# A change to a kernel

A Trainium2 kernel in raw Bass. Each change is traced through the code before it is run; then its result is given, and at the end why.

## The inputs

From the reference program:

~~~python
kernel_name = 'mk_adaln_d2_jaxref_r4_f5cc38'
~~~

The reference program's inputs, by name, type and shape:

~~~text
L0_attn_x: float32 [2, 2048, 256]
L0_attn_ln0_w: float32 [256]
L0_attn_ln0_b: float32 [256]
L0_attn_ln1_w: float32 [256]
L0_attn_ln1_b: float32 [256]
L0_attn_ln2_w: float32 [256]
L0_attn_ln2_b: float32 [256]
L0_attn_time_decay: float32 [256]
L0_attn_time_first: float32 [256]
L0_attn_tmk: float32 [256]
L0_attn_tmv: float32 [256]
L0_attn_tmr: float32 [256]
L0_attn_Wk: float32 [256, 256]
L0_attn_Wv: float32 [256, 256]
L0_attn_Wr: float32 [256, 256]
L0_attn_Wo: float32 [256, 256]
L0_attn_cmk: float32 [256]
L0_attn_cmr: float32 [256]
L0_attn_Wfk: float32 [1024, 256]
L0_attn_Wfr: float32 [256, 256]
L0_attn_Wfv: float32 [256, 1024]
L0_ffn_w1: float32 [1024, 256]
L0_ffn_b1: float32 [1024]
L0_ffn_w2: float32 [256, 1024]
L0_ffn_b2: float32 [256]
L0_c: float32 [2, 256]
L0_wmod: float32 [256, 1536]
L1_attn_wq: float32 [256, 256]
L1_attn_bq: float32 [256]
L1_attn_wk: float32 [256, 256]
L1_attn_bk: float32 [256]
L1_attn_wv: float32 [256, 256]
L1_attn_bv: float32 [256]
L1_attn_wo: float32 [256, 256]
L1_attn_bo: float32 [256]
L1_ffn_gamma_light: float32 [256]
L1_ffn_wq_light: float32 [256, 512]
L1_ffn_wkv_light: float32 [256, 1024]
L1_ffn_wo_light: float32 [512, 256]
L1_ffn_q_routing_token: float32 [256]
L1_ffn_kv_routing_token: float32 [256]
L1_ffn_gamma_heavy: float32 [256]
L1_ffn_wq_heavy: float32 [256, 512]
L1_ffn_wkv_heavy: float32 [1024, 256]
L1_ffn_wo_heavy: float32 [512, 256]
L1_c: float32 [2, 256]
L1_wmod: float32 [256, 1536]
~~~

## The kernel

This version passes the check below. Parts that the changes do not touch are left out, as marked.

~~~python
import math
from contextlib import ExitStack
import numpy as np
import concourse.bass as bass
from concourse import mybir
F32 = mybir.dt.float32
BF16 = mybir.dt.bfloat16
I32 = mybir.dt.int32
ALU = mybir.AluOpType
ACT = mybir.ActivationFunctionType
AX = mybir.AxisListType
P = 128
B = 2
T = 2048
D = 256
KD = D // P
NT = B * T // P
TT = T // P
CH = 512
# ... lines 20 to 29 left out
class Room:
# ... lines 31 to 40 left out
    def sb(self, name, shape, dt=F32):
        return self.stack.enter_context(self.nc.sbuf_tensor(f"{self.name}_{name}", shape, dt))
    def ps(self, name, shape, dt=F32):
        return self.stack.enter_context(self.nc.psum_tensor(f"{self.name}_{name}", shape, dt))
    def sem(self, name):
        self.sems.append(self.nc.alloc_semaphore(name=f"{self.name}_{name}"))
        return self.sems[-1]
class Early(Room):
# ... lines 49 to 57 left out
        for n, (_, source) in self.sources.items():
            sp.dma_start(self.at[n][:], source).then_inc(self.loaded, 16)
    def wait(self, eng):
        eng.wait_ge(self.loaded, 16 * len(self.sources))
def blocks(w):
    return w.rearrange("(k p) n -> p k n", p=P)
class Chain:
    def __init__(self, eng, sem):
        self.eng, self.sem = eng, sem
    def link(self, ins):
        ins.then_inc(self.sem, 1)
        self.eng.wait_ge(self.sem, 1)
        self.eng.sem_inc(self.sem, -1)
def sweep(eng, step):
    step(None, (0, 0), None)
    step((0, 0), (0, 1), None)
    with eng.Fori(0, NC - 1) as i:
        step((i, 1), (i + 1, 0), (i, 0))
        step((i + 1, 0), (i + 1, 1), (i, 1))
    step((NC - 1, 1), None, (NC - 1, 0))
    step(None, None, (NC - 1, 1))
# ... lines 79 to 82 left out
class Norm:
# ... lines 84 to 99 left out
    def stats_at(self, dve, chain, s, x, at):
        for j in range(CT):
            last = dve.bn_stats(self.st[:, s, j], flat(x[:, bass.ds(at + j, 1)]))
# ... lines 103 to 107 left out
    def apply_at(self, dve, chain, s, out, x, at):
# ... lines 109 to 111 left out
        for j in range(CT):
            last = dve.tensor_scalar(out[:, j:j + 1], x[:, bass.ds(at + j, 1)], self.mv[:, s, j, 0:1],
                                     self.rs[:, s, j:j + 1], ALU.subtract, ALU.mult)
        return last
    def scaled(self, dve, chain, s, out, src, scale, shift):
        for j in range(CT):
            last = dve.scalar_tensor_tensor(out(j), src(j), self.mv[:, s, j, 0:1], scale, ALU.subtract, ALU.mult)
# ... lines 119 to 122 left out
        for j in range(CT):
            last = dve.scalar_tensor_tensor(out(j), out(j), self.rs[:, s, j:j + 1], shift, ALU.mult, ALU.add)
# ... lines 125 to 129 left out
    def apply(self, dve, chain, s, out, src):
# ... lines 131 to 133 left out
        for j in range(CT):
            last = dve.tensor_scalar(out[:, j], src[:, j], self.mv[:, s, j, 0:1], self.rs[:, s, j:j + 1],
                                     ALU.subtract, ALU.mult)
# ... lines 137 to 142 left out
def phase_norms(kit, S, soon):
    nc, ins = kit.nc, kit.ins
    cols = S["cols"]
    x0, hT, rows, ident = S["x0"], S["hT"], S["rows"], S["ident"]
    with Room(nc, "nrm") as r:
# ... lines 148 to 152 left out
        pT = r.ps("pT", [P, B, KD, CH])
# ... lines 154 to 160 left out
        pR = r.ps("pR", [P, 3, 512])
        pC = r.ps("pC", [P, 32])
# ... lines 163 to 170 left out
        with nc.Block() as block:
            @block.sync
            def _(sp):
# ... lines 174 to 185 left out
                with sp.Fori(1, NC) as i:
                    for s in range(B):
                        sp.wait_ge(x_used, 1)
                        sp.sem_inc(x_used, -1)
                        sp.dma_start(xin[:, s], x_d[s, bass.ds(i, 1)].rearrange("a p j d -> p (a j) d")).then_inc(x_in[s], 16)
# ... lines 191 to 193 left out
            def _(pool):
                pool.memset(hT[:, :, :, 0:1], 0.0).then_inc(zeroed, 1)
            @block.vector
            def _(dve):
# ... lines 198 to 201 left out
                with dve.Fori(0, NC) as i:
                    c = Chain(dve, steps)
# ... lines 204 to 212 left out
                    for s in range(B):
                        dve.wait_ge(loads, 64)
                        c.link(norm.scaled(dve, c, s, lambda j: flat(x0[:, bass.ds(i * CT + s * TT + j, 1)]),
# ... lines 216 to 229 left out
                dve.tensor_scalar(gate_a[:], gate_a[:], -1.0, None, ALU.add)
# ... lines 231 to 266 left out
            def _(act):
# ... lines 268 to 290 left out
                def second_layer():
                    modulation(1)
                    act.wait_ge(loads, 64)
                    act.wait_ge(cols_done, 2)
                    pc = pC[:, 0:16].rearrange("p (l m k b) -> p l m k b", l=2, m=2, k=2)
                    act.activation(cols[:, :, 0], pc[:, :, 0], ACT.Copy)
                    act.activation(cols[:, :, 1], pc[:, :, 1], ACT.Identity, bias=ones[:, 0:1])
                def chunk(i, beside=None):
                    for n in range(3):
                        for s in range(B):
                            norm.root(act, s)
                    if beside:
                        beside()
                    for s in range(B):
                        act.wait_ge(turned, 1)
                        act.sem_inc(turned, -1)
                        for h in range(KD):
                            last = act.activation(hT[:, h, s, bass.ds(i * CH + 1, CH)], pT[:, s, h], ACT.Identity,
                                                  scale=lncol[:, 0, h:h + 1], bias=lncol[:, 1, h:h + 1])
                            if h == 0:
                                last.then_inc(n3_free, 1)
                        last.then_inc(h_ready, 1)
                chunk(0, second_layer)
                with act.Fori(1, NC) as i:
                    chunk(i)
def phase_wkv(kit, S, early):
    nc, ins = kit.nc, kit.ins
    hT, yT = S["hT"], S["hT"]
# ... lines 319 to 327 stand in the diff
        aa = r.sb("aa", [P, B, KD, CH + 1])
        bb = r.sb("bb", [P, B, KD, CH + 1])
# ... lines 330 to 336 stand in the diff
        def halves(t):
            return t.rearrange("p h n -> p (h n)")
        with nc.Block() as block:
            @block.scalar
# ... lines 341 to 347 stand in the diff
                        act.wait_ge(ex_ready, 1)
                        act.sem_inc(ex_ready, -1)
                        ee = ex[:, s].rearrange("p a h n -> p (a h n)")
                        act.preload_act_table_set("natural_log_exp_and_others")
                        act.activation(ee, ee, ACT.Exp).then_inc(e_ready, 1)
                    if before:
                        s = before[1]
                        act.wait_ge(den_ready, 1)
                        act.sem_inc(den_ready, -1)
                        act.activation(ex[:, s, 3], ex[:, s, 1], ACT.Ln).then_inc(ln_done, 1)
                        act.wait_ge(ln_done, 1)
                        act.sem_inc(ln_done, -1)
                        act.activation(ex[:, s, 3], ex[:, s, 3], ACT.Exp, scale=-1.0).then_inc(inv_ready, 1)
                    if following:
                        s = following[1]
                        act.wait_ge(y_ready, 1)
                        act.sem_inc(y_ready, -1)
# ... lines 365 to 415 stand in the diff
                        s = now[1]
                        dve.wait_ge(kv_ready, 1)
                        dve.sem_inc(kv_ready, -1)
                        k_t, v_t = kv[:, s, 0], kv[:, s, 1]
                        cur, old = pp[:, s, :, 1:CH + 1], pp[:, s, :, 0:CH]
                        for h in range(KD):
                            last = dve.tensor_tensor_scan(pp[:, s, h, 1:CH + 1], uw[:, 1, h:h + 1].broadcast_to([P, CH]),
                                                          kv[:, s, 0, h], pp[:, s, h, 0:1], ALU.add, ALU.max)
                        c.link(last)
                        for h in range(KD):
                            dve.scalar_tensor_tensor(ex[:, s, 0, h], pp[:, s, h, 0:CH], uw[:, 1, h:h + 1],
                                                     pp[:, s, h, 1:CH + 1], ALU.add, ALU.subtract)
                            last = dve.scalar_tensor_tensor(pm[:, h], kv[:, s, 0, h], uw[:, 0, h:h + 1],
                                                            pp[:, s, h, 0:CH], ALU.add, ALU.max)
                        c.link(last)
                        dve.tensor_tensor(ex[:, s, 1], k_t, cur, ALU.subtract)
                        dve.tensor_tensor(ex[:, s, 2], old, pm[:], ALU.subtract)
                        for h in range(KD):
                            last = dve.scalar_tensor_tensor(ex[:, s, 3, h], kv[:, s, 0, h], uw[:, 0, h:h + 1],
                                                            pm[:, h], ALU.add, ALU.subtract)
                        last.then_inc(ex_ready, 1)
                    if before:
                        i, s = before
                        dve.wait_ge(e_ready, 1)
                        dve.sem_inc(e_ready, -1)
                        k_v, v_t, num = kv[:, s, 0], kv[:, s, 1], ex[:, s, 0]
                        c.link(dve.tensor_tensor(k_v, ex[:, s, 1], v_t, ALU.mult))
                        for h in range(KD):
                            dve.tensor_tensor_scan(aa[:, s, h, 1:CH + 1], ex[:, s, 0, h], kv[:, s, 0, h],
                                                   aa[:, s, h, 0:1], ALU.mult, ALU.add)
                            last = dve.tensor_tensor_scan(bb[:, s, h, 1:CH + 1], ex[:, s, 0, h], ex[:, s, 1, h],
                                                          bb[:, s, h, 0:1], ALU.mult, ALU.add)
# ... lines 448 to 452 left out
                        dve.tensor_tensor(ex[:, s, 1], ex[:, s, 1], f, ALU.add).then_inc(den_ready, 1)
                        c.link(dve.tensor_tensor(num, num, v_t, ALU.add))
# ... lines 455 to 462 left out
                        c.link(dve.scalar_tensor_tensor(step, step, 2.0, inv, ALU.subtract, ALU.mult))
                        dve.scalar_tensor_tensor(yT[:, :, s, bass.ds(i * CH, CH)], step, -1.0, num, ALU.mult, ALU.mult)
                        dve.drain()
                sweep(dve, step)
def phase_channel_mix(kit, S, early, soon):
    nc, ins = kit.nc, kit.ins
    x0, hT, rows, ident = S["x0"], S["hT"], S["rows"], S["ident"]
    with Room(nc, "cmx") as r:
        Wo, Wfk, Wfv, Wfr, ln2, cm = (early.at[n] for n in ("Wo", "Wfk", "Wfv", "Wfr", "ln2", "cm"))
# ... lines 472 to 477 left out
        xm = r.sb("xm", [P, B, 2, KD, CH])
# ... lines 479 to 481 left out
        pA = r.ps("pA", [P, CT, D])
        pT = r.ps("pT", [P, KD, CH])
        pF = r.ps("pF", [P, 2, CH])
        pO = r.ps("pO", [P, 2, 512])
        consts, x_in, x_free = r.sem("consts"), [r.sem("x_in0"), r.sem("x_in1")], r.sem("x_free")
        y_ready, wo_done, pA_free = r.sem("y_ready"), r.sem("wo_done"), r.sem("pA_free")
        n_ready, turned, t_free = r.sem("n_ready"), r.sem("turned"), r.sem("t_free")
        a_steps, a_ready, xm_ready = r.sem("a_steps"), r.sem("a_ready"), r.sem("xm_ready")
# ... lines 490 to 494 left out
        with nc.Block() as block:
            @block.sync
            def _(sp):
                soon.issue(sp)
                with sp.Fori(0, NC) as i:
                    for s in range(B):
                        sp.wait_ge(x_free, 1)
                        sp.sem_inc(x_free, -1)
                        sp.dma_start(xin[:, s], x_d[s, bass.ds(i, 1)].rearrange("a p j d -> p (a j) d")).then_inc(x_in[s], 16)
            @block.scalar
            def _(act):
                early.wait(act)
                act.wait_ge(consts, 1)
                c = Chain(act, a_steps)
                def step(now, following, before):
                    if following:
                        i, s = following
                        for h in range(KD):
                            last = act.activation(yc[:, s, h], hT[:, h, s, bass.ds(i * CH, CH)], ACT.Copy)
# ... lines 514 to 526 left out
                    if following:
# ... lines 528 to 535 left out
                        for n in range(2):
                            for h in range(KD):
                                last = act.activation(xm[:, s, n, h], h2T[:, s, h, 0:CH], ACT.Copy, scale=omc[:, n, h:h + 1])
# ... lines 539 to 541 left out
                sweep(act, step)
            @block.tensor
            def _(pe):
                early.wait(pe)
                pe.sem_inc(x_free, 2)
                def step(now, following, before):
                    if now:
                        s = now[1]
                        pe.wait_ge(xm_ready, 1)
                        pe.sem_inc(xm_ready, -1)
# ... lines 552 to 564 left out
                    if now:
# ... lines 566 to 570 left out
                        for j in range(CT):
                            for k in range(KD):
                                mm = pe.matmul(pA[:, j], xm[:, s, 1, k, j * P:(j + 1) * P], Wfr[:, k],
# ... lines 574 to 588 left out
                def hidden(s, o):
                    pe.wait_ge(fk_free, 1)
                    pe.sem_inc(fk_free, -1)
                    for k in range(KD):
                        mm = pe.matmul(pF[:, o % 2], Wfk[:, k, o * P:(o + 1) * P], xm[:, s, 0, k],
# ... lines 594 to 602 left out
                sweep(pe, step)
            @block.vector
            def _(dve):
                early.wait(dve)
                dve.tensor_scalar(omc[:], cm[:], -1.0, 1.0, ALU.mult, ALU.add)
                dve.memset(h2T[:, :, :, CH:CH + 1], 0.0)
                dve.memset(norm.eps[:], EPS).then_inc(consts, 1)
# ... lines 610 to 613 left out
                c = Chain(dve, steps)
# ... lines 615 to 622 left out
                def step(now, following, before):
# ... lines 624 to 626 left out
                    if following:
# ... lines 628 to 630 left out
                        c.link(dve.tensor_tensor(x1[:, s], x0[:, bass.ds(i * CT + s * TT, CT)], pA[:], ALU.add))
# ... lines 632 to 644 left out
                    if following:
# ... lines 646 to 648 left out
                        for n in range(2):
                            for h in range(KD):
                                last = dve.scalar_tensor_tensor(xm[:, s, n, h], h2T[:, s, h, 1:CH + 1], cm[:, n, h:h + 1],
                                                                xm[:, s, n, h], ALU.mult, ALU.add)
                        last.then_inc(xm_ready, 1)
                    if now:
# ... lines 655 to 660 left out
                        c.link(dve.tensor_tensor(sg[:, s], sg[:, s], x1[:, s], ALU.add))
                        c.link(dve.tensor_tensor(sg[:, s], sg[:, s], row4(rows[:, 0, s, GATE * D:(GATE + 1) * D]), ALU.mult))
                        dve.tensor_tensor(x0[:, bass.ds(i * CT + s * TT, CT)], sg[:, s], xin[:, s], ALU.add).then_inc(x_free, 1)
                sweep(dve, step)
def binarized(kit, r, S, early, w1T, w2T):
    nc, ins, ident = kit.nc, kit.ins, S["ident"]
    with Room(nc, "bin") as q:
        w = [early.at["w1"], early.at["w2"]]
        sgn = [q.sb(f"s{n}", [P, H // P * D]) for n in range(2)]
        al = [q.sb("al0", [P, KH]), q.sb("al1", [P, KD])]
        ps = q.ps("ps", [P, 4, 4, P])
# ... lines 672 to 677 left out
        with nc.Block() as block:
            @block.scalar
            def _(act):
                early.wait(act)
                for n in range(2):
                    act.activation(view(sgn, n), w[n][:], ACT.Sign).then_inc(signed, 1)
                for g in range(len(parts) // 4):
                    act.wait_ge(turned, g + 1)
                    n, a, k = parts[4 * g]
                    src = ps[:, g % 4].rearrange("p a b -> p (a b)")
                    out = w1T[:, a, k * P:(k + 4) * P] if n == 0 else w2T[:, a:a + 2].rearrange("p a b -> p (a b)")
                    act.activation(out, src, ACT.Copy).then_inc(freed, 1)
            @block.vector
            def _(dve):
                early.wait(dve)
                dve.wait_ge(signed, 2)
                c = Chain(dve, steps)
                for n in range(2):
                    k, m = shape[n]
                    c.link(dve.tensor_reduce(al[n][:], view(w, n), AX.X, ALU.add, apply_absolute_value=True))
                    c.link(dve.tensor_scalar(al[n][:], al[n][:], 1.0 / m, None, ALU.mult))
                    for j in range(k):
                        last = dve.scalar_tensor_tensor(view(sgn, n)[:, j], view(sgn, n)[:, j], al[n][:, j:j + 1],
                                                        view(w, n)[:, j], ALU.mult, ALU.subtract)
                    c.link(last)
                    dve.tensor_tensor(w[n][:], w[n][:], view(sgn, n), ALU.add).then_inc(ready, 1)
            @block.tensor
            def _(pe):
                for i, (n, a, k) in enumerate(parts):
                    g = i // 4
                    if i % 4 == 0:
                        pe.wait_ge(ready, n + 1)
                        if g >= 4:
                            pe.wait_ge(freed, g - 3)
                    mm = pe.transpose(ps[:, g % 4, i % 4], view(w, n)[:, k, a * P:(a + 1) * P], ident[:])
                    if i % 4 == 3:
                        mm.then_inc(turned, 1)
def phase_ffn(kit, S, early, soon):
    nc, ins = kit.nc, kit.ins
    x, rows, cols, ident = S["x0"], S["rows"], S["cols"], S["ident"]
    with Room(nc, "ffn") as r:
        w1T = r.sb("w1T", [P, KD, H])
        w2T = r.sb("w2T", [P, KH, D])
        binarized(kit, r, S, early, w1T, w2T)
# ... lines 722 to 728 left out
        pT = r.ps("pT", [P, KD, CH])
        pF = r.ps("pF", [P, 4, CH])
        pO = r.ps("pO", [P, 2, 512])
        loads, consts = r.sem("loads"), r.sem("consts")
# ... lines 733 to 735 left out
        with nc.Block() as block:
            @block.sync
            def _(sp):
                sp.dma_start(b1[:], ins["b1col"]).then_inc(loads, 16)
                sp.dma_start(b2[:], ins["b2"].partition_broadcast(P)).then_inc(loads, 16)
                soon.issue(sp)
            @block.scalar
            def _(act):
                act.wait_ge(loads, 32)
                act.wait_ge(consts, 1)
                def step(now, following, before):
                    if following:
                        norm.root(act, following[1])
                    if now:
                        s = now[1]
                        for m in range(KH):
                            act.wait_ge(w1_done, 1)
                            act.sem_inc(w1_done, -1)
                            act.activation(g[:, s, m], pF[:, m % 4], ACT.Gelu, bias=b1[:, m:m + 1]).then_inc(pF_free, 1)
                        act.drain().then_inc(g_ready, 1)
                    if following:
                        s = following[1]
                        act.wait_ge(turned, 1)
                        act.sem_inc(turned, -1)
                        for h in range(KD):
                            last = act.activation(fT[:, s, h], pT[:, h], ACT.Identity,
                                                  scale=cols[:, 0, 1, h, s:s + 1], bias=cols[:, 0, 0, h, s:s + 1])
                        last.then_inc(f_ready, 1)
                sweep(act, step)
            @block.tensor
            def _(pe):
# ... lines 767 to 794 left out
                sweep(pe, step)
            @block.vector
            def _(dve):
                dve.wait_ge(loads, 32)
                dve.memset(norm.eps[:], EPS).then_inc(consts, 1)
                dve.sem_inc(o_free, 2)
                c = Chain(dve, steps)
                def step(now, following, before):
                    if following:
                        i, s = following
                        norm.stats_at(dve, c, s, x, i * CT + s * TT)
                        norm.apply_at(dve, c, s, n1[:, s], x, i * CT + s * TT).then_inc(n_ready, 1)
                    if before:
                        i, s = before
                        for j in range(CT):
                            dve.wait_ge(w2_done, 1)
                            dve.sem_inc(w2_done, -1)
                            dve.tensor_tensor(o[:, s, j], pO[:, j % 2, 0:D], b2[:], ALU.add).then_inc(o_free, 1)
                        dve.drain()
                        c.link(dve.tensor_tensor(o[:, s], o[:, s], row4(rows[:, 0, s, (3 + GATE) * D:(4 + GATE) * D]), ALU.mult))
                        xc = x[:, bass.ds(i * CT + s * TT, CT)]
                        c.link(dve.tensor_tensor(xc, xc, o[:, s], ALU.add))
                sweep(dve, step)
# ... lines 818 to 822 left out
def phase_qkv(kit, S, early):
    nc, ins = kit.nc, kit.ins
    x, cols, ident, V = S["x0"], S["cols"], S["ident"], S["V"]
    with Room(nc, "qkv") as r:
        W, bqk, bv = [early.at[n] for n in ("wq", "wk", "wv")], early.at["bqk"], early.at["bv"]
# ... lines 828 to 832 left out
        pT = r.ps("pT", [P, KD, CH])
        pF = r.ps("pF", [P, 4, CH])
        pV = r.ps("pV", [P, CT, D])
        consts = r.sem("consts")
# ... lines 837 to 840 left out
        with nc.Block() as block:
            @block.sync
            def _(sp):
                def step(now, following, before):
                    if before:
                        i, s = before
                        sp.wait_ge(p3_ready, 1)
                        sp.sem_inc(p3_ready, -1)
                        for n in range(3):
                            for m in range(2):
                                sp.dma_start(S["qk"][m, n, 2 * s:2 * s + 2, :, bass.ds(i * CH, CH)].rearrange("m p t -> p m t"),
                                             piece[:, s, n, 2 * m:2 * m + 2]).then_inc(stored[s], 16)
                sweep(sp, step)
                for s in range(B):
                    sp.wait_ge(stored[s], 96)
            @block.scalar
            def _(act):
                early.wait(act)
                act.wait_ge(consts, 2)
# ... lines 860 to 894 left out
                sweep(act, step)
            @block.tensor
            def _(pe):
                early.wait(pe)
                pe.sem_inc(pF_free, 4)
                def project(s, m):
                    pe.wait_ge(pF_free, 1)
                    pe.sem_inc(pF_free, -1)
                    for k in range(KD):
                        mm = pe.matmul(pF[:, m], W[m // 2][:, k, m % 2 * P:m % 2 * P + P], fT[:, s, k],
                                       start=(k == 0), stop=(k == KD - 1))
                    mm.then_inc(qk_done, 1)
                def step(now, following, before):
                    if now:
# ... lines 909 to 913 left out
                        for j in range(CT):
                            for k in range(KD):
                                mm = pe.matmul(pV[:, j], fT[:, s, k, j * P:(j + 1) * P], W[2][:, k],
# ... lines 917 to 927 left out
                sweep(pe, step)
            @block.vector
            def _(dve):
                early.wait(dve)
                dve.tensor_scalar(bqk[:, 0], bqk[:, 0], 0.25, None, ALU.mult).then_inc(consts, 1)
                dve.memset(norm.eps[:], EPS).then_inc(consts, 1)
                dve.sem_inc(v_free, 1)
                c = Chain(dve, steps)
                def step(now, following, before):
# ... lines 937 to 940 left out
                    if now:
# ... lines 942 to 944 left out
                        for m in range(KD):
                            last = dve.tensor_tensor(V[:, 2 * s + m, bass.ds(i * CT, CT)], pV[:, :, m * P:(m + 1) * P],
                                                     row4(bv[:, m * P:(m + 1) * P]), ALU.add)
# ... lines 948 to 950 left out
                        dve.tensor_tensor(full[:, s], full[:, s], piece[:, s, 0], ALU.subtract).then_inc(r1_ready, 1)
                    if before:
# ... lines 953 to 955 left out
                        dve.tensor_tensor(piece[:, s, 2], full[:, s], piece[:, s, 1], ALU.subtract).then_inc(p3_ready, 1)
                sweep(dve, step)
def phase_attention(kit, S):
    nc, ins = kit.nc, kit.ins
    ident, identb, V, qk = S["ident"], S["identb"], S["V"], S["qk"]
    with Room(nc, "att") as r:
# ... lines 962 to 974 left out
        ST = r.ps("ST", [P, 2, 2, CH])
        MX = r.ps("MX", [P, 3, CH])
        OV = r.ps("OV", [P, CH])
# ... lines 978 to 983 left out
        vg_ready, vg_free, steps, consts = r.sem("vg_ready"), r.sem("vg_free"), r.sem("steps"), r.sem("consts")
        chunks = list(range(NC))[::-1]
        def load(sp, i, a, c):
            for t, m in ((Q, 0), (K, 1)):
                for n, x in enumerate(PAIRS[m]):
                    src = qk[m, x, bass.ds(i, 1), 64 * a:64 * a + 64, c * CH:(c + 1) * CH]
# ... lines 990 to 1005 left out
        def pe_group(pe, eg, mxg, before=None, first=False):
# ... lines 1007 to 1108 left out
        def act_group(act, c_free, before, before_free, last=False):
# ... lines 1110 to 1124 left out
        def dve_group(dve, eg, mxg, before=None, first=False):
            ch = Chain(dve, steps)
# ... lines 1127 to 1133 left out
            def piece_step(c, k):
# ... lines 1135 to 1142 left out
                elif k == 3:
                    last = dve.tensor_tensor(mrest[:], mneg[:], mp[:, 0], ALU.subtract)
                elif k == 4:
                    last = dve.tensor_copy(mp[:, 1], mrest[:])
                else:
                    last = dve.tensor_tensor(mp[:, 2], mrest[:], mp[:, 1], ALU.subtract)
# ... lines 1149 to 1155 left out
            def out(c, eg):
# ... lines 1157 to 1161 left out
                for j in range(CT):
                    last = dve.tensor_tensor(
                        V[:, bass.ds(eg[0], 1), c * CT + j, 64 * eg[1]:64 * eg[1] + 64].rearrange("p a (h d) -> p (a h) d", h=GH),
# ... lines 1165 to 1199 left out
        with nc.Block() as block:
            @block.sync
            def _(sp):
                for a in range(2):
                    for c in chunks:
                        load(sp, 0, a, c)
                sp_group(sp, (0, 0), None)
                with sp.Fori(0, N2 - 1) as i:
                    sp_group(sp, (i, 1), (i + 1, 0))
                    sp_group(sp, (i + 1, 0), (i + 1, 1))
                sp_group(sp, (N2 - 1, 1), None)
            @block.gpsimd
            def _(pool):
                pool.memset(above[:], 0.0).then_inc(consts, 1)
                pool.memset(below[:], 0.0).then_inc(consts, 1)
                pool.wait_ge(consts, 2)
# ... lines 1216 to 1225 left out
                with pool.Fori(0, N2) as i:
                    for a in range(2):
                        pool.wait_ge(vg_free, 1)
                        pool.sem_inc(vg_free, -1)
                        src = V[:, bass.ds(i, 1), :, 64 * a:64 * a + 64].rearrange("p a j n -> p (a j) n")
# ... lines 1231 to 1234 left out
            def _(act):
                act_group(act, True, False, False)
                with act.Fori(0, N2 - 2) as _i:
                    act_group(act, True, True, True)
                    act_group(act, True, True, True)
                act_group(act, True, True, True)
                act_group(act, False, True, True)
                act_group(act, False, True, False, last=True)
            @block.tensor
            def _(pe):
                pe.wait_ge(masks, 2)
                pe.wait_ge(S["identb_ready"], 1)
                pe_group(pe, None, (0, 0), first=True)
                pe_group(pe, (0, 0), (0, 1))
                with pe.Fori(0, N2 - 1) as i:
                    pe_group(pe, (i, 1), (i + 1, 0), before=(i, 0))
                    pe_group(pe, (i + 1, 0), (i + 1, 1), before=(i, 1))
                pe_group(pe, (N2 - 1, 1), None, before=(N2 - 1, 0))
            @block.vector
            def _(dve):
                dve.tensor_copy(identb[:], ident[:]).then_inc(S["identb_ready"], 1)
                dve.sem_inc(mx_free, 3)
                dve_group(dve, None, (0, 0), first=True)
                dve_group(dve, (0, 0), (0, 1))
                with dve.Fori(0, N2 - 1) as i:
                    dve_group(dve, (i, 1), (i + 1, 0), before=(i, 0))
                    dve_group(dve, (i + 1, 0), (i + 1, 1), before=(i, 1))
                dve_group(dve, (N2 - 1, 1), None, before=(N2 - 1, 0))
# ... lines 1263 to 1267 left out
def phase_route_scores(kit, S, soon):
    nc, ins = kit.nc, kit.ins
    x, rows, ident, A, xn, sc = S["x0"], S["rows"], S["ident"], S["V"], S["xn"], S["s4"]
    with Room(nc, "rts") as r:
# ... lines 1272 to 1282 left out
        pT = r.ps("pT", [P, KD, CH])
        pA = r.ps("pA", [P, CT, D])
        loads, consts = r.sem("loads"), r.sem("consts")
# ... lines 1286 to 1288 left out
        with nc.Block() as block:
            @block.sync
            def _(sp):
                sp.dma_start(Wo[:], ins["wo"].rearrange("(k p) n -> p k n", p=P)).then_inc(loads, 16)
                sp.dma_start(bo[:], ins["bo"].partition_broadcast(P)).then_inc(loads, 16)
                for n, name in enumerate(("q_tok", "kv_tok")):
                    sp.dma_start(tok[:, n], ins[name].partition_broadcast(P)).then_inc(loads, 16)
                soon.issue(sp)
            @block.gpsimd
            def _(pool):
                def step(now, following, before):
                    if following:
                        i, s = following
                        pool.wait_ge(a_free, 1)
                        pool.sem_inc(a_free, -1)
                        for m in range(KD):
                            last = pool.tensor_copy(a[:, s, :, m * P:(m + 1) * P].unsqueeze(1),
                                                    A[:, 2 * s + m:2 * s + m + 1, bass.ds(i * CT, CT)])
                        last.then_inc(a_ready, 1)
                sweep(pool, step)
            @block.scalar
            def _(act):
                act.wait_ge(loads, 64)
                act.wait_ge(consts, 1)
                act.sem_inc(a_free, 2)
                def step(now, following, before):
                    if following:
                        s = following[1]
                        act.wait_ge(turned, 1)
                        act.sem_inc(turned, -1)
                        for k in range(KD):
                            last = act.activation(aT[:, s, k], pT[:, k], ACT.Copy)
                        last.then_inc(aT_ready, 1)
                        act.sem_inc(a_free, 1)
                    if now:
                        s = now[1]
                        act.wait_ge(h_ready, 1)
                        act.sem_inc(h_ready, -1)
                        for j in range(CT):
                            last = act.activation(junk2[:, s, j], h[:, s, j], ACT.Square, accum_out=ss[:, s, j:j + 1])
                        act.drain()
                        act.activation(ss[:, s], ss[:, s], ACT.Sqrt).then_inc(ss_ready, 1)
                    if following:
                        norm.root(act, following[1])
                act.preload_act_table_set("sqrt_and_others")
                sweep(act, step)
            @block.tensor
            def _(pe):
                pe.wait_ge(loads, 64)
                def step(now, following, before):
                    if following:
                        pe.wait_ge(a_ready, 1)
                        pe.sem_inc(a_ready, -1)
                        transposes(pe, pT, a[:, following[1]], ident[:]).then_inc(turned, 1)
                        pe.wait_ge(aT_ready, 1)
                        pe.sem_inc(aT_ready, -1)
                        pe.wait_ge(a_read, 1)
                        pe.sem_inc(a_read, -1)
                        s = following[1]
                        for j in range(CT):
                            for k in range(KD):
                                mm = pe.matmul(pA[:, j], aT[:, s, k, j * P:(j + 1) * P], Wo[:, k],
                                               start=(k == 0), stop=(k == KD - 1))
                        mm.then_inc(a_done, 1)
                sweep(pe, step)
            @block.vector
            def _(dve):
                dve.wait_ge(loads, 64)
                dve.memset(norm.eps[:], EPS).then_inc(consts, 1)
                c = Chain(dve, steps)
                def step(now, following, before):
                    if now:
                        i, s = now
                        norm.scaled(dve, c, s, lambda j: h[:, s, j], lambda j: flat(x[:, bass.ds(i * CT + s * TT + j, 1)]),
# ... lines 1363 to 1365 left out
                        for n in range(2):
                            for j in range(CT):
                                last = dve.tensor_tensor_reduce(junk[:, n, j], h[:, s, j], tok[:, n], 1.0, 0.0, ALU.mult,
                                                                ALU.add, dots[:, s, n, j:j + 1])
                        dve.drain()
                        dve.tensor_copy(sc[:].rearrange("p (n s) t -> p s n t", n=2)[:, s, :, bass.ds(i * CT, CT)], dots[:, s])
                    if following:
# ... lines 1373 to 1375 left out
                        dve.tensor_tensor(h[:, s], pA[:], row4(bo[:]), ALU.add).then_inc(a_read, 1)
                        dve.drain()
                        c.link(dve.tensor_tensor(h[:, s], h[:, s], row4(rows[:, 1, s, GATE * D:(GATE + 1) * D]), ALU.mult))
                        xc = x[:, bass.ds(i * CT + s * TT, CT)]
                        c.link(dve.tensor_tensor(xc, xc, h[:, s], ALU.add))
                        norm.stats_at(dve, c, s, x, i * CT + s * TT)
                    if now:
# ... lines 1383 to 1387 left out
                        for j in range(CT):
                            dve.tensor_scalar(xn[:, bass.ds(i * CT + s * TT + j, 1), 0:D].rearrange("p a d -> p (a d)"),
# ... lines 1390 to 1392 left out
                sweep(dve, step)
class Descent:
    def __init__(self, r, S):
# ... lines 1396 to 1415 left out
        self.consts, self.mt, self.m_ready, self.mb = r.sem("consts"), r.sem("mt"), r.sem("m_ready"), r.sem("mb")
# ... lines 1417 to 1419 left out
    def pool_start(self, pool):
        pool.memset(self.lower[:], 1.0).then_inc(self.consts, 1)
        pool.wait_ge(self.consts, 1)
        pool.affine_select(out=self.lower[:], in_=self.lower[:], compare_op=ALU.is_ge, fill=0.0, base=-1,
                           pattern=[[-1, P]], channel_multiplier=1).then_inc(self.consts, 1)
# ... lines 1425 to 1449 left out
    def dve_sum(self, dve):
        dve.wait_ge(self.e_ready, 1)
        dve.sem_inc(self.e_ready, -1)
        dve.tensor_reduce(self.es[:], self.e[:], AX.X, ALU.add).then_inc(self.es_ready, 1)
# ... lines 1454 to 1459 left out
    def dve_weights(self, dve):
        dve.tensor_tensor(self.w[:], self.nu[:, :, TT:TT + 1].broadcast_to([P, R4, TT]), self.nu[:, :, 0:TT],
                          ALU.subtract).then_inc(self.w_ready, 1)
    def dve_step(self, dve, c):
        dve.wait_ge(self.ln_ready, 1)
        dve.sem_inc(self.ln_ready, -1)
        c.link(dve.tensor_tensor(self.ln[:], self.ln[:], self.nu[:, :, TT], ALU.subtract))
        c.link(dve.tensor_tensor(self.a[:], self.lk[:], self.ln[:], ALU.subtract))
        c.link(dve.tensor_tensor(self.t[:], self.s17[:], self.a[:].unsqueeze(2).broadcast_to([P, R4, TT + 1]), ALU.add))
        c.link(dve.scalar_tensor_tensor(self.nu[:], self.t[:], 0.0, self.s17[:], ALU.max, ALU.subtract))
        self.dve_weights(dve)
    def dve_scores(self, dve, c):
# ... lines 1472 to 1477 left out
        c.link(dve.tensor_scalar(self.e[:], self.score[:], -1.0, 1.0, ALU.mult, ALU.add))
        for n in range(2):
            dve.tensor_tensor(self.xn[:, :, D + n].rearrange("p (s t) -> p s t", s=B),
                              self.score[:, n * B:(n + 1) * B], self.e[:, n * B:(n + 1) * B], ALU.add)
        dve.wait_ge(self.consts, 2)
# ... lines 1483 to 1497 left out
    def dve_rank(self, dve, n, j):
# ... lines 1499 to 1503 left out
        if j:
            dve.tensor_scalar(self.junk[:, 0:j * P], Rn[:, 0:j * P], sj, 0.0, ALU.is_ge, ALU.add,
                              accum_out=self.cnt[:, n, j, 0:1])
        dve.tensor_scalar(self.junk[:, j * P:T], Rn[:, j * P:T], sj, 0.0, ALU.is_gt, ALU.add,
# ... lines 1508 to 1515 left out
def phase_light(kit, S, early):
    nc, ins = kit.nc, kit.ins
    x, xn, rows, ident = S["x0"], S["xn"], S["rows"], S["ident"]
    with Room(nc, "lgt") as r:
        Wq, Wkv, Wo, gamma = (early.at[n] for n in ("Wq", "Wkv", "Wo", "gamma"))
        xc = r.sb("xc", [P, CT, D])
        xT = r.sb("xT", [P, KD, CH])
        qk = S["hT"][:].rearrange("p a b t -> p (a b t)")[:, 0:2 * B * KG * CH].rearrange(
# ... lines 1524 to 1532 left out
        pu = r.ps("pu", [P, 4, 512])
        pS = r.ps("pS", [P, 2, HB, P])
# ... lines 1535 to 1545 left out
        share = [(proj[0:2], proj[2:4]), (proj[4:6], proj[6:7]), (proj[7:9], proj[9:10]), (proj[10:12], proj[12:14])]
# ... lines 1547 to 1635 left out
        def pe_chunk(pe, s, more, nxt, descend, row=None):
            u = 0
            for w in range(CT):
# ... lines 1639 to 1668 left out
                if more:
                    for kind, j in share[w][0]:
# ... lines 1671 to 1683 left out
                if more:
                    for kind, j in share[w][1]:
# ... lines 1686 to 1697 left out
        def act_chunk(act, s, more, nxt, descend, row=None):
            u = 0
            for w in range(CT):
# ... lines 1701 to 1724 left out
                if more:
                    for kind, j in share[w][0]:
# ... lines 1727 to 1740 left out
                if more:
                    for kind, j in share[w][1]:
# ... lines 1743 to 1753 left out
        def dve_chunk(dve, c, s, i, nxt, descend, ranks=None):
            for w in range(CT):
# ... lines 1756 to 1776 left out
                xw = flat(x[:, bass.ds(i * CT + (s * TT + w), 1)])
                c.link(dve.tensor_tensor(xw, xw, t[:], ALU.add))
# ... lines 1779 to 1787 left out
        def pool_chunk(pool, i, s):
            pool.wait_ge(x_free, 1)
            pool.sem_inc(x_free, -1)
            pool.tensor_copy(xc[:], xn[:, bass.ds(i * CT + s * TT, CT), 0:D]).then_inc(x_ready, 1)
        with nc.Block() as block:
            @block.gpsimd
            def _(pool):
                rt.pool_start(pool)
                pool_chunk(pool, 0, 0)
                with pool.Fori(0, NC - 1) as i:
                    pool_chunk(pool, i, 1)
                    pool_chunk(pool, i + 1, 0)
                pool_chunk(pool, NC - 1, 1)
            @block.tensor
            def _(pe):
                early.wait(pe)
# ... lines 1804 to 1823 left out
            def _(act):
                early.wait(act)
# ... lines 1826 to 1845 left out
            def _(dve):
                c = Chain(dve, steps)
                dve.sem_inc(y_free, 2)
                rt.dve_start(dve, c, pS[:, 1, 0])
                dve_max(dve, c, 0)
                dve_normalise(dve, c, 0)
                for _ in range(AHEAD):
                    rt.dve_sum(dve)
                    rt.dve_step(dve, c)
                with dve.Fori(0, UP) as i:
                    dve_chunk(dve, c, 0, i, True, True)
                    dve_chunk(dve, c, 1, i, True, True)
                rt.dve_scores(dve, c)
                for n in range(R4):
                    dve_chunk(dve, c, n % 2, UP + n // 2, n < R4 - 1, False, n)
                dve.tensor_reduce(S["rank"][:], rt.cnt[:], AX.X, ALU.add)
def phase_heavy(kit, S, out_d):
# ... lines 1863 to 1866 left out
    with Room(nc, "hvy") as r:
# ... lines 1868 to 1878 left out
        flat_h = S["hT"][:].rearrange("p a b t -> p (a b t)")
# ... lines 1880 to 1891 left out
        pu = r.ps("pu", [P, 8, 512])
        loads, iota_in, consts, g_ready, g_free = r.sem("loads"), r.sem("iota_in"), r.sem("consts"), r.sem("g_ready"), r.sem("g_free")
# ... lines 1894 to 1911 left out
        with nc.Block() as block:
            @block.sync
            def _(sp):
                sp.dma_start(iota[:], ins["iota"].partition_broadcast(P)).then_inc(iota_in, 16)
                sp.dma_start(gamma[:], ins["ghcol"]).then_inc(loads, 16)
                for w, name in ((Wq, "wq_heavy"), (Wkv, "wkv_heavy"), (Wo, "wo_heavy")):
                    sp.dma_start(w[:], blocks(ins[name])).then_inc(loads, 16)
                o_v = out_d.rearrange("(c j p) d -> c p j d", j=CT, p=P)
                with sp.Fori(0, B) as b:
                    with sp.Fori(0, NC) as c:
                        sp.wait_ge(out_ready, 1)
                        sp.sem_inc(out_ready, -1)
                        sp.dma_start(o_v[bass.ds(b * NC + c, 1)].rearrange("a p j d -> p (a j) d"),
                                     x[:, bass.ds(b * TT + c * CT, CT)]).then_inc(stored, 16)
                        sp.wait_ge(stored, 16)
                        sp.sem_inc(stored, -16)
            @block.tensor
            def _(pe):
                pe.wait_ge(consts, 1)
# ... lines 1931 to 1933 left out
                with pe.Fori(0, B) as b:
                    for j in range(NG):
                        pe.matmul(pu[:, j, 0:XW], zero[:, 0:P], zero[:], start=True, stop=False)
                    with pe.Fori(0, NC) as c:
                        for t in range(CT):
                            pe.wait_ge(g_ready, 1)
                            pe.sem_inc(g_ready, -1)
                            for j in range(NG):
                                mm = pe.matmul(pu[:, j, 0:XW], G[:, t % 2, j * P:(j + 1) * P],
                                               xn[:, bass.ds(b * TT + (c * CT + t), 1)].rearrange("p a d -> p (a d)"),
# ... lines 1944 to 2109 left out
            def _(dve):
                dve.memset(zero[:], 0.0).then_inc(consts, 1)
# ... lines 2112 to 2114 left out
                ch = Chain(dve, steps)
                gates = rows[:, 1, :, (3 + GATE) * D:(4 + GATE) * D]
                with dve.Fori(0, B) as b:
                    dve.tensor_copy(gb[:].unsqueeze(1), gates[:, bass.ds(b, 1)])
                    with dve.Fori(0, NC) as c:
                        ch.link(dve.tensor_copy(rc[:], ranks[:, :, bass.ds(b * TT + c * CT, CT)]))
# ... lines 2121 to 2147 left out
                    def one_hot(c):
                        ch.link(dve.tensor_copy(rc[:], ranks[:, :, bass.ds(b * TT + c * CT, CT)]))
# ... lines 2150 to 2154 left out
                    for c in range(NC):
# ... lines 2156 to 2162 left out
                        xc = x[:, bass.ds(b * TT + c * CT, CT)]
                        ch.link(dve.tensor_tensor(xc, xc, o[:, c % 2], ALU.add))
                        dve.sem_inc(out_ready, 1)
def two_layers(nc, ins, out_d):
    with ExitStack() as ctx:
        kit = Kit(nc, ins, ctx)
        def sb(name, shape, dt=F32):
            return ctx.enter_context(nc.sbuf_tensor(name, shape, dt))
        S = {
# ... lines 2172 to 2174 left out
            "hT": sb("hT", [P, KD, B, T + 1]),
# ... lines 2176 to 2262 left out
~~~

## The check

Each version is built for the chip and then run in the instruction-level simulator with its race detector on. The run must end, and the outputs must be finite and agree with the reference within bounds. A version can fail by a data race, a semaphore race, a deadlock, NaN or inf, wrong values, a read of memory that it has not written, or a refusal by the build. The simulator fills memory that was never written with NaN and refuses most reads of bytes that still belong to an earlier tile.

## Change 1, to the kernel above

~~~diff
--- before.py
+++ after.py
@@ -319,9 +319,8 @@
     with Room(nc, "wkv") as r:
         raw = [early.at[n] for n in ("Wk", "Wv", "Wr")]
         tm, uw = early.at["tm"], early.at["uw"]
-        Wb = r.sb("Wb", [P, 3, KD, D])
-        W = raw, [Wb[:, n] for n in range(3)]
-        omt = r.sb("omt", [P, 3, KD])
+        xm = r.sb("xm", [P, 3, CH])
+        xd = r.sb("xd", [P, CH])
         kv = r.sb("kv", [P, B, 2, KD, CH])
         sr = r.sb("sr", [P, B, KD, CH])
         pp = r.sb("pp", [P, B, KD, CH + 1])
@@ -330,7 +329,7 @@
         pm = r.sb("pm", [P, KD, CH])
         ex = r.sb("ex", [P, B, 4, KD, CH])
         ps = r.ps("ps", [P, 3, KD, CH])
-        consts, mixed = r.sem("consts"), r.sem("mixed")
+        consts, xm_ready, xm_free, mix_steps = r.sem("consts"), r.sem("xm_ready"), r.sem("xm_free"), r.sem("mix_steps")
         proj_done, kv_ready, ex_ready, e_ready = r.sem("proj_done"), r.sem("kv_ready"), r.sem("ex_ready"), r.sem("e_ready")
         y_ready, steps, ps_free = r.sem("y_ready"), r.sem("steps"), r.sem("ps_free")
         den_ready, ln_done, inv_ready = r.sem("den_ready"), r.sem("ln_done"), r.sem("inv_ready")
@@ -341,7 +340,7 @@
             def _(act):
                 early.wait(act)
                 act.activation(uw[:, 1], uw[:, 1], ACT.Exp).then_inc(consts, 1)
-                act.wait_ge(consts, 5)
+                act.wait_ge(consts, 4)
                 def step(now, following, before):
                     if now:
                         s = now[1]
@@ -365,51 +364,65 @@
                         for n in range(2):
                             act.wait_ge(proj_done, 1)
                             act.sem_inc(proj_done, -1)
+                            act.sem_inc(xm_free, 1)
                             for h in range(KD):
                                 last = act.activation(kv[:, s, n, h], ps[:, n, h], ACT.Copy)
                             last.then_inc(ps_free, 1)
                         act.wait_ge(proj_done, 1)
                         act.sem_inc(proj_done, -1)
+                        act.sem_inc(xm_free, 1)
                         for h in range(KD):
                             last = act.activation(sr[:, s, h], ps[:, 2, h], ACT.Sigmoid)
                         last.then_inc(ps_free, 1)
                         act.drain().then_inc(kv_ready, 1)
                 sweep(act, step)
+            @block.gpsimd
+            def _(pool):
+                early.wait(pool)
+                pool.sem_inc(xm_free, 3)
+                c = Chain(pool, mix_steps)
+                def step(now, following, before):
+                    if following:
+                        i, s = following
+                        for k in range(KD):
+                            old = hT[:, k, s, bass.ds(i * CH, CH)]
+                            c.link(pool.tensor_tensor(xd[:], hT[:, k, s, bass.ds(i * CH + 1, CH)], old, ALU.subtract))
+                            for n in range(3):
+                                pool.wait_ge(xm_free, 1)
+                                pool.sem_inc(xm_free, -1)
+                                c.link(pool.tensor_scalar(xm[:, n], xd[:], tm[:, n, k:k + 1], None, ALU.mult))
+                                c.link(pool.tensor_tensor(xm[:, n], xm[:, n], old, ALU.add))
+                                pool.sem_inc(xm_ready, 1)
+                sweep(pool, step)
             @block.tensor
             def _(pe):
-                pe.wait_ge(mixed, 1)
+                early.wait(pe)
                 def step(now, following, before):
                     if following:
                         i, s = following
-                        for n in range(3):
-                            pe.wait_ge(ps_free, 1)
-                            pe.sem_inc(ps_free, -1)
-                            for o in range(KD):
-                                for k in range(KD):
-                                    for shift in range(2):
-                                        mm = pe.matmul(ps[:, n, o], W[shift][n][:, k, o * P:(o + 1) * P],
-                                                       hT[:, k, s, bass.ds(i * CH + 1 - shift, CH)],
-                                                       start=(k == shift == 0), stop=(k == KD - 1 and shift == 1))
-                            mm.then_inc(proj_done, 1)
+                        for k in range(KD):
+                            for n in range(3):
+                                pe.wait_ge(xm_ready, 1)
+                                pe.sem_inc(xm_ready, -1)
+                                if k == 0:
+                                    pe.wait_ge(ps_free, 1)
+                                    pe.sem_inc(ps_free, -1)
+                                for o in range(KD):
+                                    mm = pe.matmul(ps[:, n, o], raw[n][:, k, o * P:(o + 1) * P], xm[:, n],
+                                                   start=(k == 0), stop=(k == KD - 1))
+                                mm.then_inc(proj_done if k else xm_free, 1)
                 sweep(pe, step)
             @block.vector
             def _(dve):
                 dve.wait_ge(consts, 1)
                 dve.tensor_scalar(uw[:, 1], uw[:, 1], -1.0, None, ALU.mult).then_inc(consts, 1)
-                dve.tensor_scalar(omt[:], tm[:], -1.0, 1.0, ALU.mult, ALU.add).then_inc(consts, 1)
                 dve.memset(pp[:, :, :, 0:1], -1e38)
                 dve.memset(aa[:, :, :, 0:1], 0.0)
                 dve.memset(bb[:, :, :, 0:1], 0.0).then_inc(consts, 1)
                 dve.sem_inc(y_ready, 2)
                 dve.sem_inc(ps_free, 3)
-                dve.wait_ge(consts, 4)
+                dve.wait_ge(consts, 3)
                 dve.sem_inc(consts, 1)
-                for t, share in ((1, omt), (0, tm)):
-                    for n in range(3):
-                        for k in range(KD):
-                            dve.tensor_scalar(W[t][n][:, k], raw[n][:, k], share[:, n, k:k + 1], None, ALU.mult)
-                    dve.drain()
-                dve.sem_inc(mixed, 1)
                 c = Chain(dve, steps)
                 def step(now, following, before):
                     if now:
~~~

### Trace

1. The hunks in order.
 - Allocation: `Wb` and `omt` go; `xm` [P,3,CH] and `xd` [P,CH] come.
 - Semaphores: `mixed` goes; `xm_ready`, `xm_free` and `mix_steps` come.
 - Scalar: the wait on `consts` drops from 5 to 4, and `sem_inc(xm_free, 1)` is added after each `proj_done`.
 - GpSimd: a new block mixes the two hT windows into `xm`.
 - Tensor: four matmuls per bank pair over raw and scaled weights become two per bank with k as the outer loop. `mixed` is replaced by `early.wait(pe)`, and each k=0 group releases `xm_free`.
 - Vector: the `omt` op, the weight scaling and the `mixed` increment go; the wait drops from 4 to 3.

2. Space. `Wb` held 3·2·256·4 = 6144 bytes and `omt` 24. `xm` takes 6144 and `xd` 2048, so growth is 2024 bytes per partition. The total cannot be formed, because the shapes in `S` and `Early` are left out. PSUM is unchanged at 3·2 = 6 banks.

3. `consts`. ACT's Exp gives 1, the DVE negate gives 2, and the `bb` memset gives 3. The DVE wait for 3 is met, `dve.sem_inc(consts, 1)` gives 4, and ACT waits for 4. The negate waits for 1, so Exp has finished on `uw`. The `pp` and `aa` memsets carry no increment, but they precede the `bb` memset on the same FIFO engine. No wait names `mixed` any more.

4. Arithmetic. Pool computes `xd = new - old`, then `xm = xd*tm`, then `+ old`, which is tm·new + (1−tm)·old. The old code applied `tm` to shift 0 (column i·CH+1) and 1−tm to shift 1 (column i·CH), so the sum is the same. `raw[n]` is no longer scaled in place, and PE reads it unscaled, which this form needs.

5. Operand legality. The three Pool instructions read and write only SBUF: `hT`, `tm`, `xm`, `xd`. `tm[:, n, k:k+1]` is [P,1], the slice form the removed code used for `share`. Every tensor operand is [P,512]. The matmul output `ps[:, n, o]` is 512 fp32, one bank exactly. `tm` and `raw` come from `early`; both Pool and PE wait on its full count, while hT was written by the norms phase, in an earlier Block.

6. Does Pool read its own results too soon? `c.link` attaches an increment and waits for it before the next instruction. `xd` is written and waited for, then read by three `tensor_scalar` ops, each also waited for, so k=1 may overwrite it. The Trainium skill's GPSIMD page says consecutive Pool instructions are no barrier between cores; the chain supplies the wait on every one. `pool.sem_inc(xm_ready, 1)` comes after the link of the last write, so it cannot announce unfinished data.

7. Slot reuse, first trip (0,0). `xm_free` starts at 3. Pool takes tokens 1–3 for k=0, n=0..2. PE takes `xm_ready` and `ps_free` (3 to 0) and runs o=0,1 for each n; the last matmul raises `xm_free`: releases R1, R2, R3. Pool's fourth wait needs at least R1, which frees slot 0; the fifth and sixth likewise need R2 and R3. For k=1 PE raises `proj_done`, and ACT raises `xm_free` after each: R4, R5, R6. The matmuls complete in order, so `proj_done` covers o=0 as well.

8. Second trip (0,1). Can a token free the wrong slot? Wait 7 needs four releases; R7 (PE, k=0, n=0 of this trip) cannot exist before wait 7 passes, so it is R4 and slot 0 is free. Wait 8 needs a fifth, which may be R5 from ACT or R7 from PE, since ACT issues R4, then the copy that raises `ps_free`, and only later R5. If it is R7, PE has already completed k=1, n=1 and n=2 of the first trip, earlier in its queue, so slot 1 has been read. Wait 9 could be met with R5 and R7, or R7 and R8, with R6 late; PE's order protects slot 2 the same way. Wait 10 needs seven: R1–R5 plus two of R6, R7, R8, and R8 implies R7, so slot 0 is free. Wait 11 needs eight; every possible set holds R8. Wait 12 needs nine and holds R9. Each choice of increment is therefore safe for the bytes.

9. Is step 8 nevertheless a semaphore race? Two engines raise `xm_free` without order between R5 and R7, and wait 8 can be met by either. The final count is right either way and the guarded reads are ordered in both cases. The code's other counters, such as `ps_free`, already let +1 and −1 from different engines interleave, yet their increments are mutually ordered; this one is looser. It stays the main doubt. In time, Pool performs several linked 512-element ops between waits, so R5 and R6 should land well before R7.

10. PSUM. Bank (n,o) opens with `start=(k == 0)` and closes at k=1, while groups in other banks run between. A zero region is one bank, so no group clears another's bits. `ps_free` is taken once per n at k=0. ACT raises it in the same n order after its second copy, so PE never writes a bank that is being read.

11. hT aliases `yT`. DVE writes columns i·CH to i·CH+511 of stream s in its `before` stage. Pool's reads for chunk i+1 start at (i+1)·CH, so those are disjoint. For the same chunk, Pool's last `old` read is linked, then goes through `xm_ready`, matmul, `proj_done`, ACT's `kv_ready` after its drain, and DVE. The write is ordered after the read.

12. Progress. A middle trip, `step((i,1),(i+1,0),(i,0))`: Pool and PE use only `following`. ACT reaches `following` after `ex_ready` and `den_ready`, which need the earlier chunk's `kv_ready`, not this one's. Pool can stop at the first wait of the chunk until ACT has raised `xm_free` for the last one, and ACT does that before raising the `kv_ready` that DVE needs. Over 8 chunks Pool takes 48 tokens against 3 + 48 raised; PE takes 48 `xm_ready` and 24 `ps_free`; `proj_done` is 24 for 24. `xm_free` ends at 3, a leftover like `ps_free`; the Room's cleanup is left out.

13. Weighing. No certain fault was met. The riskiest new access is Pool overwriting `xm[:, n]` under a counter raised by two engines. It is closed by `mm.then_inc(proj_done if k else xm_free, 1)` together with PE's in-order completion. The forecast is a pass, with a semaphore complaint on `xm_free` next in line, then space.

Verdict before the run: it passes the check (chance of passing: 72 in 100).

### Result

The version failed with a semaphore race.

~~~text
SemaphoreRace: PE (I-1120) increments semaphore 105:wkv_xm_free from 1 to 2 and is not ordered after Pool (I-858)'s wait for it >= 1, which can be met by Activation (I-671) (incremented it to 2) and also by this update: on hardware the wait may pass after either.
~~~

## Trying a fix

Step 9 named this fault as its doubt: Pool (I-858)'s wait on `xm_free` can be met by Activation (I-671) or by PE (I-1120), whose increment from 1 to 2 is ordered after neither. The repair splits the releases by k, so that each counter has one ordered releasing engine.

~~~diff
--- before.py
+++ after.py
@@ -331,4 +331,5 @@
         ps = r.ps("ps", [P, 3, KD, CH])
         consts, xm_ready, xm_free, mix_steps = r.sem("consts"), r.sem("xm_ready"), r.sem("xm_free"), r.sem("mix_steps")
+        xm_half = r.sem("xm_half")
         proj_done, kv_ready, ex_ready, e_ready = r.sem("proj_done"), r.sem("kv_ready"), r.sem("ex_ready"), r.sem("e_ready")
         y_ready, steps, ps_free = r.sem("y_ready"), r.sem("steps"), r.sem("ps_free")
@@ -389,6 +390,7 @@
                             c.link(pool.tensor_tensor(xd[:], hT[:, k, s, bass.ds(i * CH + 1, CH)], old, ALU.subtract))
                             for n in range(3):
-                                pool.wait_ge(xm_free, 1)
-                                pool.sem_inc(xm_free, -1)
+                                free = xm_half if k else xm_free
+                                pool.wait_ge(free, 1)
+                                pool.sem_inc(free, -1)
                                 c.link(pool.tensor_scalar(xm[:, n], xd[:], tm[:, n, k:k + 1], None, ALU.mult))
                                 c.link(pool.tensor_tensor(xm[:, n], xm[:, n], old, ALU.add))
@@ -411,5 +413,5 @@
                                     mm = pe.matmul(ps[:, n, o], raw[n][:, k, o * P:(o + 1) * P], xm[:, n],
                                                    start=(k == 0), stop=(k == KD - 1))
-                                mm.then_inc(proj_done if k else xm_free, 1)
+                                mm.then_inc(proj_done if k else xm_half, 1)
                 sweep(pe, step)
             @block.vector
~~~

Scalar alone now refills `xm_free` after Pool's initial 3, and PE alone raises `xm_half`. Each k=1 wait gets its own slot's k=0 release; each next k=0 wait gets its own k=1 release. Per trip both counters take and receive three, so `xm_half` ends at 0 and `xm_free` at 3. No waiting cycle appears and no SBUF is added. One more semaphore and a hidden second fault in the new Pool block are the remaining risks, so a pass is likely. Chance of passing: 85 in 100.

The patched version passed the check.

The pass confirms that splitting the releases removes the reported race and exposes no second fault in this check; the patched version was not run on a chip. The patch cures the fault. What it gives up is small: a k=0 wait no longer accepts a release from PE, and a k=1 wait no longer accepts one from ACT. The mixing on Pool stays whole, and no other printed place needs the same mending.

## Why change 1 failed

The rule that decides the case concerns a wait for at least a count. An increment that the wait did not count is safe when it is ordered after the wait, or after the increments that the wait counted. In the numbering of steps 7 and 8, wait 8 can count R5 and leave R7 out, or the reverse, and neither release is ordered after the other or after that wait. At wait 9, R6 and R7 stand in the same relation. The message names neither trip nor slot, so which of these pairs, or the like pair of a later trip, it reports is not settled; the fault is the same for each.

Before the change PE read `hT` directly, so there was no `xm` slot to hand back, and ACT alone raised `ps_free` after its initial 3.

On a chip the bytes look safe, so only the checker objects. By the Trainium skill's TensorE page matmuls complete in program order, and R7 follows PE's first-trip reads of slots 1 and 2.

The trace in hindsight. Step 9 went wrong. It asked the right question, "Is step 8 nevertheless a semaphore race?", noted that wait 8 "can be met by either", and then let the doubt go on "The final count is right either way" and on timing, "R5 and R6 should land well before R7". Neither is an ordering, and no line was quoted that closes it. The check's own list of faults names a semaphore race apart from a data race, so safe bytes could not settle it. Step 9 already held the two unordered sources; what it lacked was the rule above, under which they are a semaphore race.

Step 8 also holds a false case: wait 9 met with "R7 and R8". R8 needs PE's second `ps_free` of that trip, which ACT raises after R5, and it needs Pool past wait 8. The two releases beyond R1–R4 that wait 9 needs are therefore R5 with either R6 or R7. The conclusion on bytes still stands.

Step 1 misdescribes the removed matmuls. The old loops over `k` and `shift` issued four per bank, eight per bank pair, and both weight sets were scaled, since `W[0]` is `raw` scaled in place. This has no bearing on the fault.

Step 13 repeated the error of step 9 by letting PE's in-order completion close a counter question. That order protects the slots, not the wait.

To carry over. When a change makes two engines raise one free-slot counter, check for each wait whether increments not ordered with each other can meet it; safe data and equal totals do not answer the semaphore race.
